# Gate matmul on image 0: input taken from the main tile slots and split into column tiles, with loads, queues and waits rearranged

A Trainium2 kernel in raw Bass, reviewed for correctness before it was run.

## The reference

~~~python
import numpy as np
import jax
import jax.numpy as jnp
def _softmax(x, axis=-1):
    return jax.nn.softmax(x, axis=axis)
def _gelu(x):
    return jax.nn.gelu(x, approximate=True)
def _silu(x):
    return jax.nn.silu(x)
def _sigmoid(x):
    return jax.nn.sigmoid(x)
def _layernorm(x, axis=-1, eps=1e-05):
    m = jnp.mean(x, axis=axis, keepdims=True)
    v = jnp.var(x, axis=axis, keepdims=True)
    return (x - m) / jnp.sqrt(v + eps)
def _scatter_add(tgt, idx, src, axis=0):
    return tgt.at[idx].add(src)
def _segment_sum(src, seg, n):
    return jax.ops.segment_sum(src, seg, n)
kernel_name = 'mk_conv_seq_d2_conv_nchw192_r2_f984e7'
def setup_inputs(seed: int=0):
    np.random.seed(seed)
    _w = jnp.asarray
    def _rec_inputs():
        import jax
        import jax.numpy as jnp
        _gk = jax.random.key(seed)
        x = -0.0001476 + 0.9999 * jax.random.normal(jax.random.fold_in(_gk, 1), (32, 96, 56, 56), jnp.float32)
        return x
    x = _rec_inputs()
    def _L0_conv_setup():
        import jax, jax.numpy as jnp
        import numpy as np
        C = 96
        DCT = 7
        EPS = 1e-05
        LOW_X = [0, 0, 1, 1, 0, 2, 2, 1, 2, 0, 3, 4, 0, 1, 3, 0, 1, 2, 3, 4, 5, 0, 1, 2, 3, 4, 5, 6, 1, 2, 3, 4]
        LOW_Y = [0, 1, 0, 1, 2, 0, 1, 2, 2, 3, 0, 0, 4, 3, 1, 5, 4, 3, 2, 1, 0, 6, 5, 4, 3, 2, 1, 0, 6, 5, 4, 3]
        def _dct_basis():
            t = jnp.arange(DCT, dtype=jnp.float32)
            fx = jnp.array(LOW_X, dtype=jnp.float32)
            fy = jnp.array(LOW_Y, dtype=jnp.float32)
            def bf(freq):
                r = jnp.cos(jnp.pi * freq[:, None] * (t[None, :] + 0.5) / DCT) / jnp.sqrt(jnp.float32(DCT))
                return jnp.where(freq[:, None] == 0, r, r * jnp.sqrt(jnp.float32(2.0)))
            bx, by = (bf(fx), bf(fy))
            return bx[:, :, None] * by[:, None, :]
        key = jax.random.key(seed)
        ks = jax.random.split(key, 16)
        n, h, w = (32, 56, 56)
        return {'x': jax.random.normal(ks[0], (n, C, h, w), jnp.float32), 'wg1': jax.random.normal(ks[1], (32, C), jnp.float32) * (2.0 / C) ** 0.5, 'bn2_g': jax.random.uniform(ks[2], (32,), jnp.float32, 0.8, 1.2), 'bn2_b': jax.random.normal(ks[3], (32,), jnp.float32) * 0.1, 'bn2_m': jax.random.normal(ks[4], (32,), jnp.float32) * 0.1, 'bn2_v': jax.random.uniform(ks[5], (32,), jnp.float32, 0.5, 1.5), 'wg2': jax.random.normal(ks[6], (32, 32), jnp.float32) * (2.0 / 32) ** 0.5, 'bg2': jax.random.normal(ks[7], (32,), jnp.float32) * 0.1, 'beta': jax.random.uniform(ks[8], (1,), jnp.float32, 0.05, 0.25), 'w1d': jax.random.normal(ks[9], (C, C, 3), jnp.float32) * (2.0 / (3 * C)) ** 0.5, 'b1d': jax.random.normal(ks[10], (C,), jnp.float32) * 0.1, 'bn1_g': jax.random.uniform(ks[11], (C,), jnp.float32, 0.8, 1.2), 'bn1_b': jax.random.normal(ks[12], (C,), jnp.float32) * 0.1, 'bn1_m': jax.random.normal(ks[13], (C,), jnp.float32) * 0.1, 'bn1_v': jax.random.uniform(ks[14], (C,), jnp.float32, 0.5, 1.5)}
    _L0_conv_all = _L0_conv_setup()
    _L0_conv_in = {k: v for k, v in _L0_conv_all.items() if k in ('wg1', 'bn2_g', 'bn2_b', 'bn2_m', 'bn2_v', 'wg2', 'bg2', 'beta', 'w1d', 'b1d', 'bn1_g', 'bn1_b', 'bn1_m', 'bn1_v')}
    del _L0_conv_all
    def _L1_conv_setup():
        import jax, jax.numpy as jnp
        import numpy as np
        DIM = 96
        K = 3
        RED = 4
        B, H, W = (4, 128, 128)
        EPS = 1e-05
        def _make_mask():
            m = np.ones((DIM, 1, K, K), np.float32)
            m[:, :, K // 2, K // 2:] = 0.0
            m[:, :, K // 2 + 1:] = 0.0
            return jnp.asarray(m)
        MASK = _make_mask()
        key = jax.random.key(seed)
        ks = jax.random.split(key, 4)
        r = DIM // RED
        return {'x': jax.random.normal(ks[0], (B, DIM, H, W), jnp.float32), 'w1': jax.random.normal(ks[1], (r, DIM), jnp.float32) * 0.05, 'gamma': jnp.ones((r,), jnp.float32), 'beta': jnp.zeros((r,), jnp.float32), 'running_mean': jnp.zeros((r,), jnp.float32), 'running_var': jnp.ones((r,), jnp.float32), 'w2': jax.random.normal(ks[2], (DIM * K * K, r), jnp.float32) * 0.05, 'b2': jnp.zeros((DIM * K * K,), jnp.float32), 'bias': jnp.zeros((DIM,), jnp.float32)}
    _L1_conv_all = _L1_conv_setup()
    _L1_conv_in = {k: v for k, v in _L1_conv_all.items() if k in ('w1', 'gamma', 'beta', 'running_mean', 'running_var', 'w2', 'b2', 'bias')}
    del _L1_conv_all
    return {'x': x, 'L0_conv_wg1': _L0_conv_in['wg1'], 'L0_conv_bn2_g': _L0_conv_in['bn2_g'], 'L0_conv_bn2_b': _L0_conv_in['bn2_b'], 'L0_conv_bn2_m': _L0_conv_in['bn2_m'], 'L0_conv_bn2_v': _L0_conv_in['bn2_v'], 'L0_conv_wg2': _L0_conv_in['wg2'], 'L0_conv_bg2': _L0_conv_in['bg2'], 'L0_conv_beta': _L0_conv_in['beta'], 'L0_conv_w1d': _L0_conv_in['w1d'], 'L0_conv_b1d': _L0_conv_in['b1d'], 'L0_conv_bn1_g': _L0_conv_in['bn1_g'], 'L0_conv_bn1_b': _L0_conv_in['bn1_b'], 'L0_conv_bn1_m': _L0_conv_in['bn1_m'], 'L0_conv_bn1_v': _L0_conv_in['bn1_v'], 'L1_conv_w1': _L1_conv_in['w1'], 'L1_conv_gamma': _L1_conv_in['gamma'], 'L1_conv_beta': _L1_conv_in['beta'], 'L1_conv_running_mean': _L1_conv_in['running_mean'], 'L1_conv_running_var': _L1_conv_in['running_var'], 'L1_conv_w2': _L1_conv_in['w2'], 'L1_conv_b2': _L1_conv_in['b2'], 'L1_conv_bias': _L1_conv_in['bias']}
def reference(x, L0_conv_wg1, L0_conv_bn2_g, L0_conv_bn2_b, L0_conv_bn2_m, L0_conv_bn2_v, L0_conv_wg2, L0_conv_bg2, L0_conv_beta, L0_conv_w1d, L0_conv_b1d, L0_conv_bn1_g, L0_conv_bn1_b, L0_conv_bn1_m, L0_conv_bn1_v, L1_conv_w1, L1_conv_gamma, L1_conv_beta, L1_conv_running_mean, L1_conv_running_var, L1_conv_w2, L1_conv_b2, L1_conv_bias):
    import jax
    import jax.numpy as jnp
    def _L0_conv_ref(x, wg1, bn2_g, bn2_b, bn2_m, bn2_v, wg2, bg2, beta, w1d, b1d, bn1_g, bn1_b, bn1_m, bn1_v):
        import jax, jax.numpy as jnp
        import numpy as np
        C = 96
        DCT = 7
        EPS = 1e-05
        LOW_X = [0, 0, 1, 1, 0, 2, 2, 1, 2, 0, 3, 4, 0, 1, 3, 0, 1, 2, 3, 4, 5, 0, 1, 2, 3, 4, 5, 6, 1, 2, 3, 4]
        LOW_Y = [0, 1, 0, 1, 2, 0, 1, 2, 2, 3, 0, 0, 4, 3, 1, 5, 4, 3, 2, 1, 0, 6, 5, 4, 3, 2, 1, 0, 6, 5, 4, 3]
        def _dct_basis():
            t = jnp.arange(DCT, dtype=jnp.float32)
            fx = jnp.array(LOW_X, dtype=jnp.float32)
            fy = jnp.array(LOW_Y, dtype=jnp.float32)
            def bf(freq):
                r = jnp.cos(jnp.pi * freq[:, None] * (t[None, :] + 0.5) / DCT) / jnp.sqrt(jnp.float32(DCT))
                return jnp.where(freq[:, None] == 0, r, r * jnp.sqrt(jnp.float32(2.0)))
            bx, by = (bf(fx), bf(fy))
            return bx[:, :, None] * by[:, None, :]
        n, c, h, w = x.shape
        g = jnp.einsum('nchw,oc->nohw', x, wg1)
        g = (g - bn2_m[None, :, None, None]) * (bn2_g / jnp.sqrt(bn2_v + EPS))[None, :, None, None] + bn2_b[None, :, None, None]
        g = jax.nn.relu(g).mean(axis=(2, 3))
        xg = g @ wg2.T + bg2
        xg = jax.nn.relu(jnp.tanh(xg)) + beta
        xg0 = jax.lax.stop_gradient(xg[0])
        s = xg0.sum()
        p_mid = jnp.round(xg0[:31] / s * c)
        param = jnp.concatenate([jnp.zeros(1, jnp.float32), p_mid, (jnp.float32(c) - p_mid.sum())[None]])
        ch = jnp.arange(c, dtype=jnp.float32)
        basis = _dct_basis()
        filt = jnp.zeros((c, DCT, DCT), jnp.float32)
        for i in range(32):
            m = (ch >= param[i]) & (ch < param[i + 1])
            filt = jnp.where(m[:, None, None], basis[i], filt)
        xp = x.reshape(n, c, DCT, h // DCT, DCT, w // DCT).mean(axis=(3, 5))
        y = jnp.sum(xp * filt[None], axis=(2, 3))
        y = y @ w1d[:, :, 1].T + b1d
        y = (y - bn1_m) * (bn1_g / jnp.sqrt(bn1_v + EPS)) + bn1_b
        y = jax.nn.relu(y)
        return x * y[:, :, None, None] + x
    def _L1_conv_ref(x, w1, gamma, beta, running_mean, running_var, w2, b2, bias):
        import jax, jax.numpy as jnp
        import numpy as np
        DIM = 96
        K = 3
        RED = 4
        B, H, W = (4, 128, 128)
        EPS = 1e-05
        def _make_mask():
            m = np.ones((DIM, 1, K, K), np.float32)
            m[:, :, K // 2, K // 2:] = 0.0
            m[:, :, K // 2 + 1:] = 0.0
            return jnp.asarray(m)
        MASK = _make_mask()
        b, c, h, w = x.shape
        pooled = x.mean(axis=(2, 3))
        t = pooled @ w1.T
        t = gamma * (t - running_mean) * jax.lax.rsqrt(running_var + EPS) + beta
        t = jax.nn.relu(t)
        wt = t @ w2.T + b2
        wt = wt.reshape(b * DIM, 1, K, K) * jnp.tile(MASK, (b, 1, 1, 1))
        out = jax.lax.conv_general_dilated(x.reshape(1, b * c, h, w), wt, window_strides=(1, 1), padding=((1, 1), (1, 1)), feature_group_count=b * DIM, dimension_numbers=('NCHW', 'OIHW', 'NCHW'))
        out = out + jnp.tile(bias, (b,))[None, :, None, None]
        return out.reshape(b, c, h, w)
    def _gn(v, G=32, eps=1e-05):
        B_, C_, H_, W_ = v.shape
        g = v.reshape(B_, G, C_ // G, H_, W_)
        m = jnp.mean(g, axis=(2, 3, 4), keepdims=True)
        s = jnp.var(g, axis=(2, 3, 4), keepdims=True)
        return ((g - m) / jnp.sqrt(s + eps)).reshape(v.shape)
    def _ln_c(v, eps=1e-06):
        m = jnp.mean(v, axis=1, keepdims=True)
        s = jnp.var(v, axis=1, keepdims=True)
        return (v - m) / jnp.sqrt(s + eps)
    def _ln_t(v, eps=1e-05):
        m = jnp.mean(v, axis=-1, keepdims=True)
        s = jnp.var(v, axis=-1, keepdims=True)
        return (v - m) / jnp.sqrt(s + eps)
    def _to_tokens(v):
        B_, C_, H_, W_ = v.shape
        return v.reshape(B_, C_, H_ * W_).transpose(0, 2, 1)
    def _from_tokens(t, like):
        B_, C_, H_, W_ = like.shape
        return t.transpose(0, 2, 1).reshape(B_, C_, H_, W_)
    x = _L0_conv_ref(x, L0_conv_wg1, L0_conv_bn2_g, L0_conv_bn2_b, L0_conv_bn2_m, L0_conv_bn2_v, L0_conv_wg2, L0_conv_bg2, L0_conv_beta, L0_conv_w1d, L0_conv_b1d, L0_conv_bn1_g, L0_conv_bn1_b, L0_conv_bn1_m, L0_conv_bn1_v)
    x = _L1_conv_ref(x, L1_conv_w1, L1_conv_gamma, L1_conv_beta, L1_conv_running_mean, L1_conv_running_var, L1_conv_w2, L1_conv_b2, L1_conv_bias)
    return x
_drawn_inputs = setup_inputs
def setup_inputs(seed=0):
    import zlib
    import numpy as np
    out = dict(_drawn_inputs(seed))
    spreads = {'L1_conv_gamma': (1.0, 0.2),
     'L1_conv_beta': (0.0, 0.1),
     'L1_conv_running_mean': (0.0, 0.1),
     'L1_conv_running_var': (1.0, 0.6),
     'L1_conv_b2': (0.0, 0.1),
     'L1_conv_bias': (0.0, 0.1)}
    factors = {'L0_conv_wg1': 5.063,
     'L0_conv_bn2_g': 6.095,
     'L0_conv_bn2_v': 4.202,
     'L0_conv_wg2': 3.75,
     'L0_conv_bg2': 5.367,
     'L0_conv_w1d': 3.513,
     'L0_conv_bn1_g': 4.579,
     'L0_conv_bn1_v': 4.308,
     'L1_conv_w1': 3.489}
    for name, (base, spread) in spreads.items():
        noise = np.random.default_rng([zlib.crc32(name.encode()), seed]).standard_normal(out[name].shape)
        drawn = base * np.exp(spread * noise) if base else spread * noise
        out[name] = jnp.asarray(drawn.astype(out[name].dtype))
    for name, factor in factors.items():
        out[name] = (out[name] * factor).astype(out[name].dtype)
    return out
~~~

## The kernel before

This version passed the check below.

Parts that the change does not touch are left out, as marked.

~~~python
from contextlib import ExitStack
import concourse.bass as bass
from concourse import mybir
NIMG, C, H, W = 32, 96, 56, 56
HW = H * W
P = 128
QUAD = 32
PER = C // QUAD
GROUP = P // QUAD
NGROUP = NIMG // GROUP
TILES = NGROUP * PER
DCT = 7
BLK = H // DCT
CELLS = DCT * DCT
NF = 32
RED = 24
HID = 32
TAPS = 4
LEFT_UP, UP, RIGHT_UP, LEFT = 0, 1, 2, 3
EPS = 1e-05
ROUND = 12582912.0
PAD = W
BANK = 512
IN_BUFS = 9
OUT_BUFS = 4
D_ROWS = 15
B_ROWS = 9
B_CHUNKS = 3
S_ROWS = 7
S_CHUNKS = 2
TOP_B = D_ROWS
TOP_S = TOP_B + B_CHUNKS * B_ROWS
BANK_G, BANK_B, BANK_D, BANK_S = 0, 2, 5, 7
D_EDGE = BANK % W
HALF = P // 2
HALVES = (slice(0, HALF), slice(HALF, P))
AHEAD = 5
TAIL = TILES - AHEAD - 1
QUARTER = HW // 4
GATE_HALF = QUARTER // 2
ARRAY_CELLS = ((0, 2), (0, 2), (0, 2))
FOLDED = (4, 7)
ARRAY_AT = (BANK_G * BANK, BANK_D * BANK, (BANK_D + 1) * BANK)
HEAD_PART = 5
ONCE = (4, 5)
E_GATE1 = 0
E_GATE2 = E_GATE1 + NF
E_CHAN = E_GATE2 + NF
E_GATE = E_CHAN + 5
E_HID = E_GATE + 6
E_END = E_HID + 4
N_ONES = 0
N_SHIFT = N_ONES + NF
N_TRI = N_SHIFT + 2 * NF
N_EDGE = N_TRI + NF
N_CHAN = N_EDGE + 2
N_BASIS = N_CHAN + C
N_TAP = N_BASIS + CELLS
N_END = N_TAP + TAPS * C
W_QUARTER = 0
W_IDENT = W_QUARTER + GROUP
W_BIAS = W_IDENT + P
W_MIX = W_BIAS + PER
W_HIDE = W_MIX + PER * C
W_IMAGE = W_HIDE + HID
W_PICK = W_IMAGE + GROUP
W_SPREAD = W_PICK + (2 * PER - 1) * QUAD
W_EYE = W_SPREAD + PER * P
W_END = W_EYE + HALF
S_MIXED = 0
S_TOTAL = S_MIXED + GROUP
S_HIDDEN = S_TOTAL + GROUP
S_TAPS = S_HIDDEN + GROUP
S_SPREAD = S_TAPS + TAPS * GROUP
S_MASK = S_SPREAD + PER * TAPS * GROUP
S_FILT = S_MASK + GROUP
S_GATE2 = S_FILT + PER * CELLS
S_SUM = S_GATE2 + 1
S_BOUNDS = S_SUM + 1
S_LATER = S_BOUNDS + 2
S_ABOVE = S_LATER + C
S_END = S_ABOVE + C
# ... lines 83 to 92 left out
def s_rows(c):
    return TOP_S + c * S_ROWS, TOP_S + (c + 1) * S_ROWS
def build(nc, x, early, narrow, wide, out):
    fp32 = mybir.dt.float32
    ALU = mybir.AluOpType
    ACT = mybir.ActivationFunctionType
    AX = mybir.AxisListType
    x_tiles = x.rearrange("n c h w -> (n c) (h w)").rearrange("(g p t) f -> g t p f", p=P, t=PER)
    out_tiles = out.rearrange("n c h w -> (n c) (h w)").rearrange("(g p t) f -> g t p f", p=P, t=PER)
    x_image0 = x[0, :, :, :].rearrange("c h w -> c (h w)").rearrange("(q t) (j f) -> t q j f", t=PER, j=GROUP)
    with ExitStack() as ctx:
        def sb(name, shape):
            return ctx.enter_context(nc.sbuf_tensor(name, shape, fp32))
        def sem(name):
            return ctx.enter_context(nc.semaphore(name))
        xin = sb("xin", [P, IN_BUFS, PAD + HW])
        xout = sb("xout", [P, OUT_BUFS, HW])
        halves = sb("halves", [P, 2, DCT, BLK * W // 2])
        gate_one = sb("gate_one", [P, PER * E_END])
        gate_w = sb("gate_w", [P, PER, P])
        gate_in = sb("gate_in", [P, E_HID - E_GATE2])
        early_sb = sb("early_sb", [C, E_END - E_GATE2])
        narrow_sb = sb("narrow_sb", [NF, N_END])
        wide_sb = sb("wide_sb", [P, W_END])
        zeros = sb("zeros", [P, BANK])
        stats = sb("stats", [P, 2, PER, CELLS])
        sums = sb("sums", [P, 2 * PER])
        by_image = sb("by_image", [P, 2, PER, GROUP])
        lift = sb("lift", [C, GROUP])
# ... lines 122 to 153 left out
        shift = narrow_sb[:, N_SHIFT:N_TRI].rearrange("p (a b) -> p a b", a=2)
        tri = narrow_sb[:, N_TRI:N_EDGE]
        edge = narrow_sb[:, N_EDGE:N_CHAN]
        chan = narrow_sb[:, N_CHAN:N_BASIS]
        basis = narrow_sb[:, N_BASIS:N_TAP]
        w_tap = narrow_sb[:, N_TAP:N_END].rearrange("p (k c) -> p k c", k=TAPS)
        bias = wide_sb[:, W_BIAS:W_MIX]
        w_mix = wide_sb[:, W_MIX:W_HIDE].rearrange("p (t c) -> p t c", t=PER)
        w_hid = wide_sb[0:C, W_HIDE:W_IMAGE]
        quarter_of = wide_sb[:, W_QUARTER:W_IDENT]
        ident = wide_sb[:, W_IDENT:W_BIAS]
        eye = wide_sb[:, W_EYE:W_END]
        image_of = wide_sb[:, W_IMAGE:W_PICK]
        pick = [wide_sb[:, W_PICK + (PER - 1 - t) * QUAD:W_PICK + (PER - 1 - t) * QUAD + C] for t in range(PER)]
        to_rows = wide_sb[0:C, W_SPREAD:W_EYE].rearrange("p (t r) -> p t r", t=PER)
        image0 = xout[:, OUT_BUFS - 1, 0:PER * QUARTER].rearrange("p (t f) -> p t f", t=PER)
        banks = ctx.enter_context(nc.psum_tensor("banks", [P, 8, BANK], fp32))
        def acc_b(c):
            return banks[:, BANK_B + c, 0:B_ROWS * W]
        def acc_s(c):
            return banks[:, BANK_G + c, 0:S_ROWS * W]
        def acc_d():
            return banks[:, BANK_D:BANK_S, :].rearrange("p b f -> p (b f)")[:, D_EDGE:D_EDGE + D_ROWS * W]
        gate_out = banks[:, BANK_G:BANK_B, :].rearrange("p b f -> p (b f)")[:, BANK - GATE_HALF:BANK + GATE_HALF]
        def array_cells_of(j):
# ... lines 179 to 211 left out
        narrow_in = sem("narrow_in")
        wide_in = sem("wide_in")
        image0_in = [sem(f"image0_in_{t}") for t in range(PER)]
        ident_in = sem("ident_in")
        array_cells = sem("array_cells")
        part_in = sem("part_in")
        loaded = [sem(f"loaded_{b}") for b in range(IN_BUFS)]
        stored = [sem(f"stored_{b}") for b in range(OUT_BUFS)]
        zeroed = sem("zeroed")
        gate_placed = sem("gate_placed")
        pad_zeroed = sem("pad_zeroed")
        expo_set = sem("expo_set")
        rsqrt_done = sem("rsqrt_done")
        fold = sem("fold")
        folded = sem("folded")
        gate_mm = sem("gate_mm")
        gate_relu = sem("gate_relu")
        gate2_mm = sem("gate2_mm")
        gate_tanh = sem("gate_tanh")
# ... lines 231 to 264 left out
        s_out = sem("s_out")
        tap0_done = sem("tap0_done")
        tap2_done = sem("tap2_done")
        d_out = sem("d_out")
        edge_begun = sem("edge_begun")
        edge_out = sem("edge_out")
        block = ctx.enter_context(nc.Block())
        @block.sync
        def _(sp):
            sp.dma_start(gate_one[:, :], early.rearrange("(q j t) e -> q j (t e)", j=1, t=PER).broadcast_to(
                [QUAD, GROUP, PER * E_END])).then_inc(gate_one_in, 16)
            sp.dma_start(wide_sb[:, 0:W_BIAS], wide[:, 0:W_BIAS]).then_inc(ident_in, 16)
            for t in range(PER):
                sp.dma_start(image0[:, t, :], x_image0[t]).then_inc(image0_in[t], 16)
            def load(k, first=0, end=H):
                return sp.dma_start(xin[:, k % IN_BUFS, PAD + first * W:PAD + end * W],
                                    x_tiles[k // PER, k % PER][:, first * W:end * W])
            def store(k, first=0, end=H):
                sp.dma_start(out_tiles[k // PER, k % PER][:, first * W:end * W],
                             xout[:, k % OUT_BUFS, first * W:end * W]).then_inc(stored[k % OUT_BUFS], 16)
            def store_crossed(k, first, end):
                for own, other in (HALVES, HALVES[::-1]):
                    sp.dma_start(out_tiles[k // PER, k % PER][own, first * W:end * W],
                                 xout[other, k % OUT_BUFS, first * W:end * W]).then_inc(stored[k % OUT_BUFS], 16)
            load(0).then_inc(loaded[0], 16)
            load(1).then_inc(loaded[1], 16)
            load(2, 0, HEAD_PART * BLK).then_inc(part_in, 16)
            load(2, HEAD_PART * BLK, H).then_inc(loaded[2], 16)
            sp.dma_start(wide_sb[:, W_BIAS:W_END], wide[:, W_BIAS:W_END]).then_inc(wide_in, 16)
            for k in range(PER, IN_BUFS):
                load(k).then_inc(loaded[k], 16)
            for k in range(TILES - 1):
                sp.wait_ge(conv_s, S_CHUNKS * (k + 1))
                sp.wait_ge(b_out, B_CHUNKS * (k + 1))
                sp.wait_ge(edge_out, k + 1)
                if k + IN_BUFS < TILES:
                    load(k + IN_BUFS).then_inc(loaded[k % IN_BUFS], 16)
                sp.wait_ge(d_out, k + 1)
                sp.wait_ge(s_out, evictions(k, S_CHUNKS))
                if crossed(k):
                    store(k, 0, TOP_S)
# ... lines 306 to 308 left out
            k = TILES - 1
            sp.wait_ge(s_out, evictions(k, 1))
            store_crossed(k, *s_rows(0))
            sp.wait_ge(edge_out, TILES)
            sp.wait_ge(b_out, B_CHUNKS * k + 2)
            sp.wait_ge(d_out, TILES)
            store(k, 0, b_rows(1)[1])
            sp.wait_ge(s_out, evictions(k, S_CHUNKS))
            store_crossed(k, *s_rows(1))
            sp.wait_ge(b_out, B_CHUNKS * TILES)
            store(k, *b_rows(2))
            for b in range(OUT_BUFS):
                last = TILES - OUT_BUFS + b
                sp.wait_ge(stored[b], landed(last) + 16 * (stores(last) if last < k else 6))
        @block.gpsimd
        def _(pool):
            eng = nc.gpsimd
            eng.memset(expo[:, :], -0.5).then_inc(expo_set, 1)
            pool.wait_ge(expo_set, 1)
            pool.wait_ge(fold, 3)
            eng.tensor_tensor(rs_gate[:, :], b_gate[:, :], expo[:, 0:1], ALU.pow).then_inc(rsqrt_done, 1)
            eng.tensor_tensor(rs_chan[:, :], b_chan[:, :], expo[0:C, :], ALU.pow).then_inc(rsqrt_done, 1)
            eng.tensor_tensor(rs_hid[:, :], b_hid[:, :], expo[0:HID, 0:1], ALU.pow).then_inc(rsqrt_done, 1)
            def fold_once(j, first=0, end=DCT):
                cells = xin[:, j % IN_BUFS, PAD:].rearrange("p (a h f) -> p a h f", a=DCT, h=2)[:, first:end, :, :]
                eng.tensor_tensor(halves[:, j % 2, first:end, :], cells[:, :, 0, :], cells[:, :, 1, :],
                                  ALU.add).then_inc(once_folded, 1)
            def fold_twice(j):
                cells = halves[:, j % 2, :, :].rearrange("p a (h f) -> p a h f", h=2)
                eng.tensor_tensor(cells[:, :, 0, :], cells[:, :, 0, :], cells[:, :, 1, :],
                                  ALU.add).then_inc(twice_folded, 1)
            for j in range(2):
                pool.wait_ge(loaded[j], 16)
                fold_once(j, *FOLDED)
            for j in ONCE:
                pool.wait_ge(loaded[j], 16)
                pool.wait_ge(cells_done, 2)
                fold_once(j)
            def diagonals(k):
                pool.wait_ge(wide_in, 16)
                pool.wait_ge(coef_done, k // PER + 1)
                pool.wait_ge(conv_s, S_CHUNKS * (k - 1))
                each = coef[:, k // PER % 2, k % PER, :].rearrange("p (a f) -> p a f", f=1)
                eng.tensor_tensor(diag[:, k % 2, :, :], eye.rearrange("p (a f) -> p a f", a=1).broadcast_to([P, TAPS, HALF]),
                                  each.broadcast_to([P, TAPS, HALF]), ALU.mult).then_inc(tail_diag_done, 1)
            for k in range(TILES):
                if k + 1 < TILES and crossed(k + 1):
                    diagonals(k + 1)
                pool.wait_ge(coef_done, k // PER + 1)
                pool.wait_ge(pad_zeroed, 1)
                if k >= OUT_BUFS:
                    pool.wait_ge(stored[k % OUT_BUFS], landed(k))
                pool.wait_ge(loaded[k % IN_BUFS], 16 * (k // IN_BUFS + 1))
                n = TOP_S
                rows = grid(k)[:, 0:n, 0:2]
                each = coef[:, k // PER % 2, k % PER, UP:RIGHT_UP + 1].rearrange("p (r c) -> p r c", r=1)
                eng.tensor_tensor(edges[:, 0:2, 0:n].rearrange("p c r -> p r c"), rows, each.broadcast_to([P, n, 2]),
                                  ALU.mult).then_inc(edge_begun, 1)
                pool.wait_ge(edge_begun, 2 * k + 1)
                eng.tensor_tensor(edges[:, 2, 0:n], edges[:, 0, 0:n], edges[:, 1, 0:n], ALU.add).then_inc(edge_begun, 1)
                pool.wait_ge(edge_begun, 2 * k + 2)
                eng.tensor_tensor(result(k)[:, 0:n, 0], edges[:, 2, 0:n],
                                  bias[:, k % PER:k % PER + 1].broadcast_to([P, n]), ALU.add).then_inc(edge_out, 1)
                j = k + AHEAD + 1
                if j < TILES:
                    pool.wait_ge(loaded[j % IN_BUFS], 16 * (j // IN_BUFS + 1))
                    pool.wait_ge(cells_done, j - 1)
                    fold_once(j)
                    pool.wait_ge(once_folded, j - ONCE[0] + 3)
                    fold_twice(j)
        @block.vector
        def _(dve):
            vec = nc.vector
            vec.memset(zeros[:, :], 0.0).then_inc(zeroed, 1)
            vec.memset(xin[:, :, 0:PAD], 0.0).then_inc(pad_zeroed, 1)
            dve.wait_ge(gate_one_in, 16)
            dve.wait_ge(ident_in, 16)
            for t in range(PER):
                vec.tensor_tensor(gate_w[:, t, :].rearrange("p (j o) -> p j o", j=GROUP),
                                  gate_one[:, E_END * t:E_END * t + NF].rearrange("p (j o) -> p j o", j=1).broadcast_to(
                                      [P, GROUP, NF]),
                                  quarter_of.rearrange("p (j o) -> p j o", o=1).broadcast_to([P, GROUP, NF]),
                                  ALU.mult).then_inc(gate_placed, 1)
            dve.wait_ge(early_in, 16)
            for j in range(GROUP):
                vec.tensor_copy(gate_in[QUAD * j:QUAD * (j + 1), :], early_sb[0:NF, 0:E_HID - E_GATE2]).then_inc(gate_copied, 1)
            vec.tensor_scalar(b_chan[:, :], chan_par[:, 4:5], EPS, None, ALU.add).then_inc(fold, 1)
            vec.tensor_scalar(b_hid[:, :], hid_par[:, 3:4], EPS, None, ALU.add).then_inc(fold, 1)
            dve.wait_ge(gate_copied, GROUP)
            vec.tensor_scalar(b_gate[:, :], gate_par[:, 3:4], EPS, None, ALU.add).then_inc(fold, 1)
            dve.wait_ge(rsqrt_done, 1)
            vec.tensor_tensor(a_gate[:, :], gate_par[:, 0:1], rs_gate[:, :], ALU.mult).then_inc(fold, 1)
            dve.wait_ge(fold, 4)
            vec.tensor_tensor(b_gate[:, :], gate_par[:, 2:3], a_gate[:, :], ALU.mult).then_inc(fold, 1)
            dve.wait_ge(fold, 5)
            vec.tensor_tensor(b_gate[:, :], gate_par[:, 1:2], b_gate[:, :], ALU.subtract).then_inc(folded, 1)
            dve.wait_ge(rsqrt_done, 3)
            vec.tensor_tensor(a_chan[:, :], chan_par[:, 2:3], rs_chan[:, :], ALU.mult).then_inc(fold, 1)
            vec.tensor_tensor(b_chan[:, :], chan_par[:, 0:1], chan_par[:, 1:2], ALU.subtract).then_inc(fold, 1)
            vec.tensor_tensor(a_hid[:, :], hid_par[:, 0:1], rs_hid[:, :], ALU.mult).then_inc(fold, 1)
            dve.wait_ge(fold, 8)
            vec.tensor_tensor(b_chan[:, :], b_chan[:, :], a_chan[:, :], ALU.mult).then_inc(fold, 1)
            vec.tensor_tensor(b_hid[:, :], hid_par[:, 2:3], a_hid[:, :], ALU.mult).then_inc(fold, 1)
            dve.wait_ge(fold, 10)
            vec.tensor_tensor(b_chan[:, :], b_chan[:, :], chan_par[:, 3:4], ALU.add).then_inc(folded, 1)
            vec.tensor_tensor(b_hid[:, :], hid_par[:, 1:2], b_hid[:, :], ALU.subtract).then_inc(folded, 1)
            vec.tensor_scalar(a_hid[:, :], a_hid[:, :], 1.0 / HW, None, ALU.mult).then_inc(folded, 1)
            def cells_of(j, first=0, end=DCT):
                return stats[:, 0, j % PER, first * DCT:end * DCT].rearrange("p (a c) -> p a c", c=DCT)
# ... lines 418 to 442 left out
            def weigh_cells(g):
                dve.wait_ge(cells_done, PER * (g + 1))
                vec.tensor_tensor(stats[:, 1, :, :].rearrange("p t c -> p (t c)"),
                                  stats[:, 0, :, :].rearrange("p t c -> p (t c)"), p_filt, ALU.mult).then_inc(weighed, 1)
                dve.wait_ge(weighed, g + 1)
                vec.tensor_reduce(sums[:, :], stats[:, :, :, :].rearrange("p k t c -> p (k t) c"), AX.X,
                                  ALU.add).then_inc(summed, 1)
                dve.wait_ge(summed, g + 1)
                vec.tensor_tensor(by_image[:, :, :, :].rearrange("p k t n -> p (k t) n"),
                                  sums[:, :].rearrange("p (a n) -> p a n", n=1).broadcast_to([P, 2 * PER, GROUP]),
                                  of_image(2 * PER), ALU.mult).then_inc(sums_done, 1)
            def total_step(g):
                dve.wait_ge(lift_done, g + 1)
                vec.scalar_tensor_tensor(out=total[:, :], in0=lift[:, :], scalar=1.0, in1=p_total,
                                         op0=ALU.add, op1=ALU.mult).then_inc(total_done, 1)
            def gained_step(g):
                dve.wait_ge(taps_mm, g + 1)
                vec.scalar_tensor_tensor(out=taps[:, :, :],
                                         in0=lift[:, :].rearrange("p (k n) -> p k n", k=1).broadcast_to([C, TAPS, GROUP]),
                                         scalar=1.0, in1=p_taps, op0=ALU.add, op1=ALU.mult).then_inc(gained_done, 1)
            def coef_steps(g):
                dve.wait_ge(spread_mm, g + 1)
                vec.tensor_tensor(spread[:, :, :], p_spread, image_of.rearrange("p (a n) -> p a n", a=1).broadcast_to(
                    [P, PER * TAPS, GROUP]), ALU.mult).then_inc(spread_done, 1)
                dve.wait_ge(spread_done, g + 1)
                if g > 1:
                    dve.wait_ge(edge_out, PER * (g - 1))
                vec.tensor_reduce(coef[:, g % 2, :, :].rearrange("p t k -> p (t k)"), spread[:, :, :],
                                  AX.X, ALU.add).then_inc(coef_done, 1)
            dve.wait_ge(gate_tanh, 1)
            vec.tensor_scalar(xg[:, :], gate_act[:, :], 0.0, gate_par[0:NF, 5:6], ALU.max, ALU.add).then_inc(xg_done, 1)
            dve.wait_ge(s_mm, 1)
            vec.reciprocal(inv_s[:, :], p_s).then_inc(assign, 1)
            dve.wait_ge(assign, 1)
            vec.tensor_scalar(share[:, :], xg[:, :], inv_s[:, 0:1], float(C), ALU.mult, ALU.mult).then_inc(assign, 1)
            dve.wait_ge(assign, 2)
            vec.tensor_scalar(count[:, :], share[:, :], ROUND, -ROUND, ALU.add, ALU.add).then_inc(counted, 1)
            dve.wait_ge(loaded[0], 16)
            sum_direct(0, 2, 3)
            dve.wait_ge(narrow_in, 16)
            dve.wait_ge(bounds_mm, 1)
            vec.tensor_tensor(bounds[:, :], p_bounds, edge, ALU.add).then_inc(assign, 1)
            dve.wait_ge(assign, 3)
            vec.tensor_scalar(p_above, chan, bounds[:, 0:1], None, ALU.is_ge).then_inc(assign, 1)
            dve.wait_ge(assign, 4)
            vec.scalar_tensor_tensor(out=hit[:, :], in0=chan, scalar=bounds[:, 1:2], in1=p_above,
                                     op0=ALU.is_lt, op1=ALU.mult).then_inc(hit_done, 1)
            sum_direct(0, 3, 4)
            dve.wait_ge(later_mm, 1)
            vec.scalar_tensor_tensor(out=chosen[:, :, :].rearrange("p t q -> p (t q)"), in0=p_later, scalar=0.5,
                                     in1=hit[:, :], op0=ALU.is_lt, op1=ALU.mult).then_inc(chosen_done, 1)
            sum_once_folded(0, 1, *FOLDED)
            sum_array(0).then_inc(cells_done, 1)
            dve.wait_ge(loaded[1], 16)
            sum_direct(1, 2, FOLDED[0])
            sum_once_folded(1, 2, *FOLDED)
            sum_array(1).then_inc(cells_done, 1)
            dve.wait_ge(part_in, 16)
            sum_direct(2, 2, HEAD_PART)
            dve.wait_ge(loaded[2], 16)
            sum_direct(2, HEAD_PART, DCT)
            sum_array(2).then_inc(cells_done, 1)
            dve.wait_ge(mask_set, 1)
            dve.wait_ge(filt_mm, 1)
            weigh_cells(0)
            dve.wait_ge(loaded[PER], 16)
            sum_direct(PER, 0, 3)
            total_step(0)
# ... lines 511 to 517 left out
            vec.tensor_scalar(acc_d(), above_rows(0, 0, D_ROWS), weight(0, UP), bias[:, 0:1],
                              ALU.mult, ALU.add).then_inc(seeded_d, 1)
            def tap(k, which):
                irows, cols, ocols = window(0, D_ROWS, which)
# ... lines 522 to 525 left out
                else:
                    dve.wait_ge(tap2_done, k + 1)
                    if k >= OUT_BUFS:
                        dve.wait_ge(stored[k % OUT_BUFS], landed(k))
                acc = acc_d().rearrange("p (r c) -> p r c", c=W)[:, :, ocols]
                to = result(k)[:, 0:D_ROWS, ocols] if which == LEFT else acc
                return vec.scalar_tensor_tensor(out=to, in0=grid(k)[:, irows, cols], scalar=weight(k, which),
                                                in1=acc, op0=ALU.mult, op1=ALU.add)
            def finish_b(k, c):
# ... lines 535 to 537 left out
                if k >= OUT_BUFS:
                    dve.wait_ge(stored[k % OUT_BUFS], landed(k))
                vec.scalar_tensor_tensor(out=result(k)[:, first:end, ocols], in0=grid(k)[:, irows, cols],
                                         scalar=weight(k, LEFT), in1=acc_b(c).rearrange("p (r c) -> p r c", c=W)[:, :, ocols],
                                         op0=ALU.mult, op1=ALU.add).then_inc(b_out, 1)
            for k in range(TILES):
                g, t = k // PER, k % PER
# ... lines 545 to 559 left out
                tap(k, LEFT).then_inc(d_out, 1)
                if k + AHEAD < TILES:
                    sum_ahead(k + AHEAD)
                if t == 0 and ahead:
                    weigh_cells(g + 1)
            finish_b(TILES - 1, 2)
        @block.scalar
        def _(act):
            sca = nc.scalar
            sca.dma_start(early_sb[:, :], early[:, E_GATE2:E_END]).then_inc(early_in, 16)
            sca.dma_start(narrow_sb[:, :], narrow).then_inc(narrow_in, 16)
            act.wait_ge(zeroed, 1)
            sca.activation(gate_act[:, :], zeros[0:NF, 0:1], ACT.Tanh)
            act.wait_ge(folded, 1)
            act.wait_ge(gate_mm, 1)
            sca.activation(gate_out, gate_out, ACT.Relu, bias=b_gate[:, :], scale=a_gate[:, :],
                           accum_out=gate_sum[:, :]).then_inc(gate_relu, 1)
            act.wait_ge(gate2_mm, 1)
            sca.activation(gate_act[:, :], p_gate2, ACT.Tanh, bias=gate_par[0:NF, 4:5],
                           scale=1.0 / HW).then_inc(gate_tanh, 1)
            act.wait_ge(chosen_done, 1)
            sca.activation(chosen_rows[:, :, :, :],
                           chosen[:, :, :].rearrange("p t (j q) -> p t j q", j=1).broadcast_to([NF, PER, GROUP, QUAD]),
                           ACT.Copy).then_inc(rows_chosen, 1)
            act.wait_ge(wide_in, 16)
            act.wait_ge(filt_mm, 1)
            sca.activation(p_mask, image_of, ACT.Copy).then_inc(mask_set, 1)
            def lift_relu(g):
                act.wait_ge(total_mm, g + 1)
                sca.activation(lift[:, :], p_mixed, ACT.Relu, bias=b_chan[:, :],
                               scale=a_chan[:, :]).then_inc(lift_done, 1)
            def hidden_relu(g):
                act.wait_ge(hidden_mm, g + 1)
                sca.activation(hidden[:, :], p_hidden, ACT.Relu, bias=b_hid[:, :],
                               scale=a_hid[:, :]).then_inc(hidden_done, 1)
            def diagonal(k, which):
                act.wait_ge(coef_done, k // PER + 1)
                sca.activation(diag[:, k % 2, which, :], eye, ACT.Copy, scale=weight(k, which)).then_inc(diag_done, 1)
            def seed(k, acc, first, end):
                act.wait_ge(loaded[k % IN_BUFS], 16 * (k // IN_BUFS + 1))
                return sca.activation(acc, above_rows(k, first, end), ACT.Identity, bias=bias[:, k % PER:k % PER + 1],
                                      scale=weight(k, UP))
            def seed_b(k, c):
                if k > 0:
                    act.wait_ge(b_out, B_CHUNKS * (k - 1) + c + 1)
                seed(k, acc_b(c), *b_rows(c)).then_inc(seeded_b, 1)
            def seed_d(k):
                act.wait_ge(d_out, k)
                seed(k, acc_d(), 0, D_ROWS).then_inc(seeded_d, 1)
            def finish_s(k, c):
                first, end = s_rows(c)
                act.wait_ge(conv_s, S_CHUNKS * k + c + 1)
                if k >= OUT_BUFS:
                    act.wait_ge(stored[k % OUT_BUFS], landed(k))
                if crossed(k):
                    sca.activation(xout[:, k % OUT_BUFS, first * W:end * W], acc_s(c), ACT.Identity,
                                   bias=bias[:, k % PER:k % PER + 1]).then_inc(s_out, 1)
                    return
                for own, other in (HALVES, HALVES[::-1]):
                    sca.activation(xout[own, k % OUT_BUFS, first * W:end * W], acc_s(c)[other, :], ACT.Identity,
                                   bias=bias[other, k % PER:k % PER + 1]).then_inc(s_out, 1)
            act.wait_ge(folded, 4)
            lift_relu(0)
            hidden_relu(0)
            act.wait_ge(pad_zeroed, 1)
            diagonal(0, LEFT_UP)
            diagonal(0, UP)
            seed_b(0, 0)
            diagonal(0, RIGHT_UP)
            diagonal(0, LEFT)
            seed_b(0, 1)
            for k in range(TILES):
# ... lines 632 to 640 left out
                if k + 1 < TILES:
                    if not crossed(k + 1):
                        for which in (LEFT_UP, UP, RIGHT_UP, LEFT):
                            diagonal(k + 1, which)
                    act.wait_ge(coef_done, (k + 1) // PER + 1)
                    seed_b(k + 1, 0)
                    seed_b(k + 1, 1)
# ... lines 648 to 650 left out
        def _(pe):
# ... lines 652 to 655 left out
            def sum_cells(j, begin, stop):
# ... lines 657 to 661 left out
                if stop == BLK:
                    ins.then_inc(array_cells, 1)
            pe.wait_ge(zeroed, 1)
            def prime(bank):
                mm(banks[:, bank, :], zeros[:, 0:P], zeros[:, :], start=True, stop=True)
            def keep_warm(products, columns=BANK):
                for _ in range(products):
                    mm(banks[:, BANK_G + 1, 0:columns], zeros[:, 0:P], zeros[:, 0:columns], start=True, stop=True)
            prime(BANK_B)
            prime(BANK_B + 1)
            warm(1)
            pe.wait_ge(gate_placed, PER)
            for t in range(PER):
                if t == PER - 1:
                    warm(2)
                pe.wait_ge(image0_in[t], 16)
                for half in range(2):
                    part = slice(GATE_HALF * half, GATE_HALF * (half + 1))
                    ins = mm(gate_out[:, part], gate_w[:, t, :], image0[:, t, part], start=(t == 0), stop=(t == PER - 1))
            ins.then_inc(gate_mm, 1)
            warm(2)
            pe.wait_ge(gate_relu, 1)
            mm(p_gate2, w_gate2, gate_sum[:, :], start=True, stop=True).then_inc(gate2_mm, 1)
            warm(1)
            pe.wait_ge(narrow_in, 16)
            pe.wait_ge(xg_done, 1)
            mm(p_s, ones, xg[:, :], start=True, stop=True).then_inc(s_mm, 1)
            warm(1)
            pe.wait_ge(counted, 1)
            for b in range(2):
                ins = mm(p_bounds[:, b:b + 1], shift[:, b, :], count[:, :], start=True, stop=True)
            ins.then_inc(bounds_mm, 1)
            pe.wait_ge(loaded[0], 16)
            sum_cells(0, 0, 3)
            pe.wait_ge(hit_done, 1)
            mm(p_later, tri, hit[:, :], start=True, stop=True).then_inc(later_mm, 1)
            sum_cells(0, 3, BLK)
            pe.wait_ge(rows_chosen, 1)
            for t in range(PER):
                ins = mm(p_filt[:, CELLS * t:CELLS * (t + 1)],
                         chosen_rows[:, t, :, :].rearrange("p j q -> p (j q)"), basis,
                         start=True, stop=True)
            ins.then_inc(filt_mm, 1)
            def mix(g):
                pe.wait_ge(sums_done, g + 1)
                for t in range(PER):
                    mm(p_mixed, w_mix[:, t, :], by_image[:, 1, t, :], start=(t == 0), stop=(t == PER - 1))
                for t in range(PER):
                    ins = mm(p_total, pick[t], by_image[:, 0, t, :], start=(t == 0), stop=(t == PER - 1))
                ins.then_inc(total_mm, 1)
            def hide(g):
                pe.wait_ge(total_done, g + 1)
                mm(p_hidden, w_hid, total[:, :], start=True, stop=True).then_inc(hidden_mm, 1)
            def make_taps(g):
                pe.wait_ge(hidden_done, g + 1)
                for which in range(TAPS):
                    ins = mm(p_taps[:, which, :], w_tap[:, which, :], hidden[:, :], start=True, stop=True)
                ins.then_inc(taps_mm, 1)
            def spread_taps(g):
                pe.wait_ge(gained_done, g + 1)
                for t in range(PER):
                    ins = mm(p_spread[:, TAPS * t:TAPS * (t + 1), :], to_rows[:, t, :], taps[:, :, :],
                             start=True, stop=True)
                ins.then_inc(spread_mm, 1)
            def add_b(k, c, which):
                irows, cols, ocols = window(*b_rows(c), which)
# ... lines 728 to 739 left out
            def begin_b(k, c):
                pe.wait_ge(seeded_b, B_CHUNKS * k + c + 1)
                add_b(k, c, LEFT_UP)
            def end_b(k, c):
                add_b(k, c, RIGHT_UP).then_inc(conv_b, 1)
            def begin_s(k, c):
                if k > 0:
                    pe.wait_ge(s_out, evictions(k - 1, c + 1))
                add_s(k, c, UP)
            def end_s(k, c):
                add_s(k, c, LEFT).then_inc(conv_s, 1)
            pe.wait_ge(loaded[1], 16)
            sum_cells(1, 0, BLK)
            pe.wait_ge(part_in, 16)
# ... lines 754 to 766 left out
            for k in range(TILES):
                g, t = k // PER, k % PER
                ahead = g + 1 < NGROUP
                if crossed(k):
                    pe.wait_ge(tail_diag_done, k - TAIL + 1)
                else:
                    pe.wait_ge(diag_done, TAPS * k + (2 if k == 0 else TAPS))
                begin_b(k, 0)
                begin_s(k, 0)
                add_s(k, 0, LEFT_UP)
                if k == 0:
                    pe.wait_ge(diag_done, TAPS)
                end_b(k, 0)
                add_s(k, 0, RIGHT_UP)
# ... lines 781 to 797 left out
def constants():
# ... lines 799 to 813 left out
    k[:, N_SHIFT + NF:N_TRI] = high
    k[NF - 1, N_EDGE + 1] = C
    k[:, N_TRI:N_EDGE] = np.tril(np.ones((NF, NF)), -1)
    rows = np.arange(P)
    for t in range(PER):
        k[:, N_CHAN + QUAD * t:N_CHAN + QUAD * (t + 1)] = PER * np.arange(QUAD) + t
    basis = wave(low_x)[:, :, None] * wave(low_y)[:, None, :]
    k[:, N_BASIS:N_TAP] = basis.reshape(NF, CELLS) / (BLK * BLK)
    w = np.zeros((P, W_END), np.float32)
    w[:, W_QUARTER:W_IDENT] = rows[:, None] % GROUP == np.arange(GROUP)
    w[:, W_IDENT:W_BIAS] = np.eye(P)
    w[:, W_EYE:W_END] = rows[:, None] % HALF == np.arange(HALF)
    w[:, W_IMAGE:W_PICK] = rows[:, None] // QUAD == np.arange(GROUP)
    w[:, W_PICK + (PER - 1) * QUAD:][:, :QUAD] = rows[:, None] % QUAD == np.arange(QUAD)
    for t in range(PER):
        w[QUAD * t:QUAD * (t + 1), W_SPREAD + P * t:W_SPREAD + P * (t + 1)] = np.arange(QUAD)[:, None] == rows % QUAD
    return k, w
def kernel(x, L0_conv_wg1, L0_conv_bn2_g, L0_conv_bn2_b, L0_conv_bn2_m, L0_conv_bn2_v, L0_conv_wg2,
           L0_conv_bg2, L0_conv_beta, L0_conv_w1d, L0_conv_b1d, L0_conv_bn1_g, L0_conv_bn1_b, L0_conv_bn1_m,
# ... lines 833 to 856 left out
    wide[:, W_BIAS:W_MIX] = np.tile(a(L1_conv_bias).reshape(QUAD, PER), (GROUP, 1))
    wide[:, W_MIX:W_HIDE] = np.tile(mix, (GROUP, 1))
# ... lines 859 to 862 left out
    args = [nc.dram_tensor(name, v.shape, mybir.dt.float32, kind="ExternalInput").ap() for name, v in arrays.items()]
    out = nc.dram_tensor("out", (NIMG, C, H, W), mybir.dt.float32, kind="ExternalOutput").ap()
# ... lines 865 to 868 left out
~~~

## The change

The gate needs only image 0, which already occupies partitions 0 to 31 of the first three input tiles. The change therefore drops the separate staged copy of the image, the block-placed weight `gate_w` and the selector `quarter_of`. The ACT queue loads those 32 partitions straight into `xin`, while the SP queue loads the other 96. The gate product becomes four 32x32 matmuls per half, one per quarter of the image, each writing its own 32 PSUM partitions, so the start-up path moves less data and no longer waits for VectorE to build weights.

~~~diff
--- before.py
+++ after.py
@@ -56,10 +56,9 @@
 N_CHAN = N_EDGE + 2
 N_BASIS = N_CHAN + C
 N_TAP = N_BASIS + CELLS
 N_END = N_TAP + TAPS * C
-W_QUARTER = 0
-W_IDENT = W_QUARTER + GROUP
+W_IDENT = 0
 W_BIAS = W_IDENT + P
 W_MIX = W_BIAS + PER
 W_HIDE = W_MIX + PER * C
 W_IMAGE = W_HIDE + HID
@@ -98,19 +97,17 @@
     ACT = mybir.ActivationFunctionType
     AX = mybir.AxisListType
     x_tiles = x.rearrange("n c h w -> (n c) (h w)").rearrange("(g p t) f -> g t p f", p=P, t=PER)
     out_tiles = out.rearrange("n c h w -> (n c) (h w)").rearrange("(g p t) f -> g t p f", p=P, t=PER)
-    x_image0 = x[0, :, :, :].rearrange("c h w -> c (h w)").rearrange("(q t) (j f) -> t q j f", t=PER, j=GROUP)
     with ExitStack() as ctx:
         def sb(name, shape):
             return ctx.enter_context(nc.sbuf_tensor(name, shape, fp32))
         def sem(name):
             return ctx.enter_context(nc.semaphore(name))
         xin = sb("xin", [P, IN_BUFS, PAD + HW])
         xout = sb("xout", [P, OUT_BUFS, HW])
         halves = sb("halves", [P, 2, DCT, BLK * W // 2])
-        gate_one = sb("gate_one", [P, PER * E_END])
-        gate_w = sb("gate_w", [P, PER, P])
+        gate_one = sb("gate_one", [QUAD, PER * E_END])
         gate_in = sb("gate_in", [P, E_HID - E_GATE2])
         early_sb = sb("early_sb", [C, E_END - E_GATE2])
         narrow_sb = sb("narrow_sb", [NF, N_END])
         wide_sb = sb("wide_sb", [P, W_END])
@@ -159,15 +156,13 @@
         w_tap = narrow_sb[:, N_TAP:N_END].rearrange("p (k c) -> p k c", k=TAPS)
         bias = wide_sb[:, W_BIAS:W_MIX]
         w_mix = wide_sb[:, W_MIX:W_HIDE].rearrange("p (t c) -> p t c", t=PER)
         w_hid = wide_sb[0:C, W_HIDE:W_IMAGE]
-        quarter_of = wide_sb[:, W_QUARTER:W_IDENT]
         ident = wide_sb[:, W_IDENT:W_BIAS]
         eye = wide_sb[:, W_EYE:W_END]
         image_of = wide_sb[:, W_IMAGE:W_PICK]
         pick = [wide_sb[:, W_PICK + (PER - 1 - t) * QUAD:W_PICK + (PER - 1 - t) * QUAD + C] for t in range(PER)]
         to_rows = wide_sb[0:C, W_SPREAD:W_EYE].rearrange("p (t r) -> p t r", t=PER)
-        image0 = xout[:, OUT_BUFS - 1, 0:PER * QUARTER].rearrange("p (t f) -> p t f", t=PER)
         banks = ctx.enter_context(nc.psum_tensor("banks", [P, 8, BANK], fp32))
         def acc_b(c):
             return banks[:, BANK_B + c, 0:B_ROWS * W]
         def acc_s(c):
@@ -217,9 +212,8 @@
         part_in = sem("part_in")
         loaded = [sem(f"loaded_{b}") for b in range(IN_BUFS)]
         stored = [sem(f"stored_{b}") for b in range(OUT_BUFS)]
         zeroed = sem("zeroed")
-        gate_placed = sem("gate_placed")
         pad_zeroed = sem("pad_zeroed")
         expo_set = sem("expo_set")
         rsqrt_done = sem("rsqrt_done")
         fold = sem("fold")
@@ -270,27 +264,24 @@
         edge_out = sem("edge_out")
         block = ctx.enter_context(nc.Block())
         @block.sync
         def _(sp):
-            sp.dma_start(gate_one[:, :], early.rearrange("(q j t) e -> q j (t e)", j=1, t=PER).broadcast_to(
-                [QUAD, GROUP, PER * E_END])).then_inc(gate_one_in, 16)
-            sp.dma_start(wide_sb[:, 0:W_BIAS], wide[:, 0:W_BIAS]).then_inc(ident_in, 16)
-            for t in range(PER):
-                sp.dma_start(image0[:, t, :], x_image0[t]).then_inc(image0_in[t], 16)
-            def load(k, first=0, end=H):
-                return sp.dma_start(xin[:, k % IN_BUFS, PAD + first * W:PAD + end * W],
-                                    x_tiles[k // PER, k % PER][:, first * W:end * W])
+            def load(k, first=0, end=H, parts=slice(0, P)):
+                return sp.dma_start(xin[parts, k % IN_BUFS, PAD + first * W:PAD + end * W],
+                                    x_tiles[k // PER, k % PER][parts, first * W:end * W])
+            others = slice(QUAD, P)
             def store(k, first=0, end=H):
                 sp.dma_start(out_tiles[k // PER, k % PER][:, first * W:end * W],
                              xout[:, k % OUT_BUFS, first * W:end * W]).then_inc(stored[k % OUT_BUFS], 16)
             def store_crossed(k, first, end):
                 for own, other in (HALVES, HALVES[::-1]):
                     sp.dma_start(out_tiles[k // PER, k % PER][own, first * W:end * W],
                                  xout[other, k % OUT_BUFS, first * W:end * W]).then_inc(stored[k % OUT_BUFS], 16)
-            load(0).then_inc(loaded[0], 16)
-            load(1).then_inc(loaded[1], 16)
-            load(2, 0, HEAD_PART * BLK).then_inc(part_in, 16)
-            load(2, HEAD_PART * BLK, H).then_inc(loaded[2], 16)
+            load(0, parts=others).then_inc(loaded[0], 16)
+            sp.dma_start(wide_sb[:, 0:W_BIAS], wide[:, 0:W_BIAS]).then_inc(ident_in, 16)
+            load(1, parts=others).then_inc(loaded[1], 16)
+            load(2, 0, HEAD_PART * BLK, others).then_inc(part_in, 16)
+            load(2, HEAD_PART * BLK, H, others).then_inc(loaded[2], 16)
             sp.dma_start(wide_sb[:, W_BIAS:W_END], wide[:, W_BIAS:W_END]).then_inc(wide_in, 16)
             for k in range(PER, IN_BUFS):
                 load(k).then_inc(loaded[k], 16)
             for k in range(TILES - 1):
@@ -337,8 +328,9 @@
                 cells = halves[:, j % 2, :, :].rearrange("p a (h f) -> p a h f", h=2)
                 eng.tensor_tensor(cells[:, :, 0, :], cells[:, :, 0, :], cells[:, :, 1, :],
                                   ALU.add).then_inc(twice_folded, 1)
             for j in range(2):
+                pool.wait_ge(image0_in[j], 16)
                 pool.wait_ge(loaded[j], 16)
                 fold_once(j, *FOLDED)
             for j in ONCE:
                 pool.wait_ge(loaded[j], 16)
@@ -350,8 +342,9 @@
                 pool.wait_ge(conv_s, S_CHUNKS * (k - 1))
                 each = coef[:, k // PER % 2, k % PER, :].rearrange("p (a f) -> p a f", f=1)
                 eng.tensor_tensor(diag[:, k % 2, :, :], eye.rearrange("p (a f) -> p a f", a=1).broadcast_to([P, TAPS, HALF]),
                                   each.broadcast_to([P, TAPS, HALF]), ALU.mult).then_inc(tail_diag_done, 1)
+            pool.wait_ge(image0_in[2], 16)
             for k in range(TILES):
                 if k + 1 < TILES and crossed(k + 1):
                     diagonals(k + 1)
                 pool.wait_ge(coef_done, k // PER + 1)
@@ -380,16 +373,8 @@
         def _(dve):
             vec = nc.vector
             vec.memset(zeros[:, :], 0.0).then_inc(zeroed, 1)
             vec.memset(xin[:, :, 0:PAD], 0.0).then_inc(pad_zeroed, 1)
-            dve.wait_ge(gate_one_in, 16)
-            dve.wait_ge(ident_in, 16)
-            for t in range(PER):
-                vec.tensor_tensor(gate_w[:, t, :].rearrange("p (j o) -> p j o", j=GROUP),
-                                  gate_one[:, E_END * t:E_END * t + NF].rearrange("p (j o) -> p j o", j=1).broadcast_to(
-                                      [P, GROUP, NF]),
-                                  quarter_of.rearrange("p (j o) -> p j o", o=1).broadcast_to([P, GROUP, NF]),
-                                  ALU.mult).then_inc(gate_placed, 1)
             dve.wait_ge(early_in, 16)
             for j in range(GROUP):
                 vec.tensor_copy(gate_in[QUAD * j:QUAD * (j + 1), :], early_sb[0:NF, 0:E_HID - E_GATE2]).then_inc(gate_copied, 1)
             vec.tensor_scalar(b_chan[:, :], chan_par[:, 4:5], EPS, None, ALU.add).then_inc(fold, 1)
@@ -476,8 +461,9 @@
             dve.wait_ge(assign, 1)
             vec.tensor_scalar(share[:, :], xg[:, :], inv_s[:, 0:1], float(C), ALU.mult, ALU.mult).then_inc(assign, 1)
             dve.wait_ge(assign, 2)
             vec.tensor_scalar(count[:, :], share[:, :], ROUND, -ROUND, ALU.add, ALU.add).then_inc(counted, 1)
+            dve.wait_ge(image0_in[0], 16)
             dve.wait_ge(loaded[0], 16)
             sum_direct(0, 2, 3)
             dve.wait_ge(narrow_in, 16)
             dve.wait_ge(bounds_mm, 1)
@@ -492,12 +478,14 @@
             vec.scalar_tensor_tensor(out=chosen[:, :, :].rearrange("p t q -> p (t q)"), in0=p_later, scalar=0.5,
                                      in1=hit[:, :], op0=ALU.is_lt, op1=ALU.mult).then_inc(chosen_done, 1)
             sum_once_folded(0, 1, *FOLDED)
             sum_array(0).then_inc(cells_done, 1)
+            dve.wait_ge(image0_in[1], 16)
             dve.wait_ge(loaded[1], 16)
             sum_direct(1, 2, FOLDED[0])
             sum_once_folded(1, 2, *FOLDED)
             sum_array(1).then_inc(cells_done, 1)
+            dve.wait_ge(image0_in[2], 16)
             dve.wait_ge(part_in, 16)
             sum_direct(2, 2, HEAD_PART)
             dve.wait_ge(loaded[2], 16)
             sum_direct(2, HEAD_PART, DCT)
@@ -565,9 +553,13 @@
             finish_b(TILES - 1, 2)
         @block.scalar
         def _(act):
             sca = nc.scalar
-            sca.dma_start(early_sb[:, :], early[:, E_GATE2:E_END]).then_inc(early_in, 16)
+            sca.dma_start(gate_one[:, :], early.rearrange("(q t) e -> q (t e)", t=PER)).then_inc(gate_one_in, 16)
+            for t in range(PER):
+                sca.dma_start(xin[0:QUAD, t, PAD:], x_tiles[0, t][0:QUAD, :]).then_inc(image0_in[t], 16)
+                if t == 0:
+                    sca.dma_start(early_sb[:, :], early[:, E_GATE2:E_END]).then_inc(early_in, 16)
             sca.dma_start(narrow_sb[:, :], narrow).then_inc(narrow_in, 16)
             act.wait_ge(zeroed, 1)
             sca.activation(gate_act[:, :], zeros[0:NF, 0:1], ACT.Tanh)
             act.wait_ge(folded, 1)
@@ -617,8 +609,10 @@
                     return
                 for own, other in (HALVES, HALVES[::-1]):
                     sca.activation(xout[own, k % OUT_BUFS, first * W:end * W], acc_s(c)[other, :], ACT.Identity,
                                    bias=bias[other, k % PER:k % PER + 1]).then_inc(s_out, 1)
+            for t in range(PER):
+                act.wait_ge(image0_in[t], 16)
             act.wait_ge(folded, 4)
             lift_relu(0)
             hidden_relu(0)
             act.wait_ge(pad_zeroed, 1)
@@ -669,16 +663,19 @@
                     mm(banks[:, BANK_G + 1, 0:columns], zeros[:, 0:P], zeros[:, 0:columns], start=True, stop=True)
             prime(BANK_B)
             prime(BANK_B + 1)
             warm(1)
-            pe.wait_ge(gate_placed, PER)
+            pe.wait_ge(gate_one_in, 16)
             for t in range(PER):
                 if t == PER - 1:
                     warm(2)
                 pe.wait_ge(image0_in[t], 16)
                 for half in range(2):
                     part = slice(GATE_HALF * half, GATE_HALF * (half + 1))
-                    ins = mm(gate_out[:, part], gate_w[:, t, :], image0[:, t, part], start=(t == 0), stop=(t == PER - 1))
+                    for j in range(GROUP):
+                        pixels = slice(PAD + QUARTER * j + part.start, PAD + QUARTER * j + part.stop)
+                        ins = mm(gate_out[QUAD * j:QUAD * (j + 1), part], gate_one[:, E_END * t:E_END * t + NF],
+                                 xin[0:QUAD, t, pixels], start=(t == 0), stop=(t == PER - 1))
             ins.then_inc(gate_mm, 1)
             warm(2)
             pe.wait_ge(gate_relu, 1)
             mm(p_gate2, w_gate2, gate_sum[:, :], start=True, stop=True).then_inc(gate2_mm, 1)
@@ -690,8 +687,9 @@
             pe.wait_ge(counted, 1)
             for b in range(2):
                 ins = mm(p_bounds[:, b:b + 1], shift[:, b, :], count[:, :], start=True, stop=True)
             ins.then_inc(bounds_mm, 1)
+            pe.wait_ge(ident_in, 16)
             pe.wait_ge(loaded[0], 16)
             sum_cells(0, 0, 3)
             pe.wait_ge(hit_done, 1)
             mm(p_later, tri, hit[:, :], start=True, stop=True).then_inc(later_mm, 1)
@@ -819,9 +817,8 @@
         k[:, N_CHAN + QUAD * t:N_CHAN + QUAD * (t + 1)] = PER * np.arange(QUAD) + t
     basis = wave(low_x)[:, :, None] * wave(low_y)[:, None, :]
     k[:, N_BASIS:N_TAP] = basis.reshape(NF, CELLS) / (BLK * BLK)
     w = np.zeros((P, W_END), np.float32)
-    w[:, W_QUARTER:W_IDENT] = rows[:, None] % GROUP == np.arange(GROUP)
     w[:, W_IDENT:W_BIAS] = np.eye(P)
     w[:, W_EYE:W_END] = rows[:, None] % HALF == np.arange(HALF)
     w[:, W_IMAGE:W_PICK] = rows[:, None] // QUAD == np.arange(GROUP)
     w[:, W_PICK + (PER - 1) * QUAD:][:, :QUAD] = rows[:, None] % QUAD == np.arange(QUAD)
~~~

## The check

The check is the build for the chip, then a run in the instruction-level simulator with its race detector on. The run must end, and the outputs must be finite and agree with the reference within bounds. The ways it can end:

A. it passes
B. a data race: two accesses to the same memory (SBUF, PSUM or DRAM) that nothing orders, a PSUM bank conflict among them
C. a semaphore race: a wait that different increments can meet, or an increment or clear that is not ordered with a wait and can change what the wait sees
D. deadlock or hang: instructions wait on each other for ever, whether the build finds the cycle, the simulator stops, or the run times out
E. NaN or inf turns up in an output or on the way
F. wrong values: finite, but they differ from the reference by more than the check allows
G. a read of memory that was never written or still holds another tile's data, or an access out of bounds
H. the build refuses the kernel: no space, an operand or instruction that the hardware rules do not allow, or a check of the builder such as low-precision accumulation
I. the chip stops the program with an error

## The review, before the run

**Layout.** `x_tiles` maps row `g*384 + p*3 + t`, so partitions 0 to 31 of tiles 0 to 2 are image 0, channel `3q+t`. `gate_one` is loaded as `"(q t) e -> q (t e)"`, so row q, block t is also channel `3q+t`. Contraction over q, accumulated over t, covers all 96 channels. Output partition `32j+o` matches the old `(j o)` order. The four-fold `gate_in`, `b_gate` and `w_gate2` therefore still fit.

**Indices.** `QUARTER` is 784 and `GATE_HALF` is 392. `pixels` ends at PAD+3136, the end of the slot. Half 0 fills columns 120 to 511 of bank 0 and half 1 fills columns 0 to 391 of bank 1, so no matmul crosses a bank. All 128 partitions of `gate_out` are written before the Relu.

**PSUM accumulation.** Four groups are open in each bank, in different quadrants. The Trainium skill's PSUM page gives `first_mm` a zero region of the bank times the quadrants written. A start at j=1 therefore does not clear j=0. The four share row group 0 and differ only in column tile. The S convolution appears to keep two half-partition groups in one bank already, judging from `acc_s(c)[other, :]` and the 64-wide `eye`.

**`gate_mm`.** Only the last of 24 matmuls increments it. The Trainium skill's TensorE page says matmuls complete in program order. `conv_s`, at one increment per chunk, seems to rely on the same thing.

**`xin` slots 0 to 2.** There are two writers on disjoint partitions, ACT DMA 0:32 and SP DMA 32:128. Each reader needs both semaphores:
- Pool: `pool.wait_ge(image0_in[j], 16)` for j=0,1, then `image0_in[2]` before the edge loop, plus `loaded`.
- VectorE: `image0_in[0]`, `[1]` and `[2]` each precede the first `sum_direct` of that tile. The taps come later in program order.
- ScalarE: it waits for all three before the first `seed_b`.
- TensorE: it waits for each in the gate loop, ahead of every `sum_cells`.

The `pad_zeroed` memset touches only columns 0:PAD, disjoint from both loads.

**Slot reuse.** `load(k + IN_BUFS)` follows `conv_s`, `b_out` and `edge_out`. `conv_s` comes from TensorE after its gate reads and its `image0_in` waits, so the ACT-queue write and the new reader are both ordered before the reload.

**Lost transitive orders.** `gate_placed` used to carry `ident_in`, `gate_one_in` and the pad memset to TensorE. `pe.wait_ge(gate_one_in, 16)` and `pe.wait_ge(ident_in, 16)` replace the first two, the latter ahead of the first `sum_cells`. The pad order still arrives through ScalarE's `pad_zeroed` wait and `diag_done`. `warm` already ran before `gate_placed`, so it cannot depend on `ident`.

**Counts.** `loaded[0..2]`, `part_in`, `ident_in`, `gate_one_in` and each `image0_in[t]` get one increment of 16 and are waited for at 16. Later `loaded` targets, `16*(k//9+1)`, are unchanged.

**Deadlock.** The ACT DMAs are issued before any ACT wait. Of the DMA semaphores, VectorE's early path needs only `early_in`. TensorE's gate needs only DMAs and `zeroed`. There is no cycle.

**Other storage.** The image-0 alias in `xout` is gone, which removes a hazard. `gate_one` shrinks and `gate_w` disappears. Removing `W_QUARTER` shifts the wide columns consistently, because every offset derives from `W_IDENT`.

**Numerics.** The former products with zeros vanish. The fp32 sums are otherwise the same, so the rounding in `count` sees practically the same input.

**Least trusted place.** It is the output slice `gate_out[QUAD * j:QUAD * (j + 1), part]` at starts 32 and 96. The visible convolution code only suggests starts 0 and 64, and `mm` is not shown. A builder that infers tile positions could refuse 96. The TensorE page lists 0/32/64/96 as legal, with a 32-row, 32-column tile, so this should build.

Chances: A 77%, B 5%, C 1%, D 1%, E 1%, F 4%, G 1%, H 9%, I 1%.

Forecast: A

## The result

The version passed the check. It also gave the right result on a Trainium2 chip.

## Which parts matter

Each of these was run through the same check:

- the change without its part at lines 500 to 621 (from `dve.wait_ge(part_in, 16)`) of the kernel before: deadlocked ("DeadlockException: Deadlock detected! / simulate(): machine quiescent with 13 timeline(s) still parked — deadlock: /   core 0 I-1202: parked on DeviceAcquire { device: Engine { engine: Activation, component: WAIT_STAGE }, role: OTHER, parts: DeviceParts { mask: 65535, mode: 0 } }")

## Why

The whole change passes, and its result on the chip was right. The risk lay in four places.

**Two writers per slot.** Slots 0 to 2 of `xin` are now filled from two queues. ACT writes partitions 0 to 31 with `sca.dma_start(xin[0:QUAD, t, PAD:], x_tiles[0, t][0:QUAD, :])`, and SP writes 32 to 127 through `others`. The ranges are disjoint and each DMA has its own semaphore, so no count mixes the two. A full-height reader must be ordered after both.

GpSimd is the reader that most needs its new waits. Apart from `loaded[j]`, which covers SP's load alone, `fold_once(j, *FOLDED)` for j=0,1 follows only `expo_set` and `fold`, neither of which depends on the gate. For j=1, only `pool.wait_ge(image0_in[j], 16)` stands between ACT's load and that read. Without it, reading the code predicts a race on partitions 0 to 31 (not run).

VectorE and ScalarE are covered twice. TensorE waits for all three `image0_in[t]` before the matmul that carries `gate_mm`. ScalarE waits for `gate_mm` ahead of its Relu. VectorE waits for `gate_tanh`, which follows through `gate_relu` and `gate2_mm`, ahead of its first `sum_direct`. Their explicit waits therefore repeat an order that already holds. Whether the check would pass without those waits alone was not run.

**Moved producers.** SP's loads of `gate_one` and of the staged image are deleted, and ACT must increment `gate_one_in` and all three `image0_in[t]`. The run with a part left out shows the dependence. The part at lines 500 to 621 contains VectorE's wait on `image0_in[2]`, all the new ACT DMAs and ScalarE's wait loop. Without it no stream increments `gate_one_in` or `image0_in`.

In code order, the producer should be the first instruction of the ACT stream, ahead of any wait there. TensorE's `pe.wait_ge(gate_one_in, 16)` comes after the two `prime` calls and `warm(1)`. With the producer gone TensorE stops there, `gate_mm` never arrives, and ScalarE, VectorE and SP stall behind it. GpSimd stops at `image0_in[0]`. This is a missing increment, not a cycle. The message names an instruction parked on the Activation `WAIT_STAGE`, which fits ScalarE being stalled, but it gives only the id I-1202, which nothing printed ties to a line of the code.

In the whole change the DMAs stand before `act.wait_ge(zeroed, 1)`. Placing them after `act.wait_ge(gate_mm, 1)` would have made a true cycle, since TensorE needs them to produce `gate_mm` (not run).

**Four column tiles in one bank.** Each `mm` writes `gate_out[QUAD * j:QUAD * (j + 1), part]`, one quadrant. `start=(t == 0)` clears bits only in that bank and quadrant, so the four groups do not disturb one another. The halves fill columns 120 to 511 of bank 0 and 0 to 391 of bank 1. Had both halves shared a bank, the second start would have cleared the first half's bits, and t=1 would have overwritten its sum. Operands start at partition 0 on both sides, and outputs start at 0, 32, 64 and 96, which the build accepted. Row q, block t is channel 3q+t in both operands, so the contraction pairs the right channels.

**Lost order.** The removed `gate_placed` also carried `ident_in` to TensorE. `pe.wait_ge(ident_in, 16)` before the first `sum_cells` replaces it.

**Not settled.** The one run with a part left out removes the DMAs together with two groups of waits, so it proves the DMAs necessary and says nothing of any single wait. The bodies of `mm` and `warm` are not visible.

## On a chip

The simulator pass alone leaves open whether the four column tiles and the split loads behave the same on silicon; the reported chip run answers that, for that run, with a right result. Whether start-up became faster, and whether repeated runs with other DMA timings agree, rests on nothing shown.

## The review in hindsight

The forecast was right. The deciding steps were the list of readers of `xin` slots 0 to 2 by engine, each with its wait on `image0_in`, and the remark under Deadlock that "The ACT DMAs are issued before any ACT wait". The run with a part left out confirms how much depends on those DMAs.

One loose sentence is "Each reader needs both semaphores". Being ordered after both loads is what a full-height reader needs, and VectorE and ScalarE already had the order after ACT's load through `gate_tanh` and `gate_mm`. The review traced the order that was lost with `gate_placed` and, under Slot reuse, used TensorE's `image0_in` waits for SP's reload, but it did not trace the order that the gate gives VectorE and ScalarE. It thus did not single out GpSimd's fold for j=1 as the place where a new `image0_in` wait carries the order alone.

The least trusted place, output starts at 32 and 96, proved legal in the build and on the chip.

## What to carry to other kernels

When a load moves from one queue to another, find the increment for every wait that is kept: in the run without the moved DMAs, waits with no producer ended in a deadlock. When one buffer gets two writers, list all its readers and check that each is ordered after every writer whose part it reads, directly or through another engine's semaphore. When accumulation groups that each begin with a start are open at once in one PSUM bank, check that each keeps to its own 32-partition quadrants, because on trn2 a start clears the bits of the whole bank in the quadrants it writes; check separately which row tiles and which other engines touch that bank at the same time.
